# A change to a kernel

A Trainium2 kernel in raw Bass. Each change is traced through the code before it is run; then its result is given, and at the end why.

## The inputs

From the reference program:

~~~python
kernel_name = 'mk_gnn_ffn_d1_gnn_r32_56d0f5'
~~~

The reference program's inputs, by name, type and shape:

~~~text
x: float32 [3125, 256]
src: int32 [53125]
dst: int32 [53125]
L0_gnn_W1a: float32 [256, 512]
L0_gnn_b1a: float32 [512]
L0_gnn_W1b: float32 [512, 512]
L0_gnn_b1b: float32 [512]
L0_gnn_W2a: float32 [512, 512]
L0_gnn_b2a: float32 [512]
L0_gnn_W2b: float32 [512, 256]
L0_gnn_b2b: float32 [256]
L0_gnn_eps1: float32 []
L0_gnn_eps2: float32 []
L0_ffn_Wg: float32 [256, 8]
L0_ffn_bg: float32 [8]
L0_ffn_W1: float32 [8, 256, 512]
L0_ffn_b1: float32 [8, 512]
L0_ffn_W2: float32 [8, 512, 256]
L0_ffn_b2: float32 [8, 256]
~~~

## The kernel

This version passes the check below. Parts that the changes do not touch are left out, as marked.

~~~python
from contextlib import ExitStack
import concourse.bass as bass
from concourse import mybir
F32 = mybir.dt.float32
F32R = mybir.dt.float32r
F16 = mybir.dt.float16
I32 = mybir.dt.int32
U8 = mybir.dt.uint8
ALU = mybir.AluOpType
ACT = mybir.ActivationFunctionType
AX_X = mybir.AxisListType.X
ds = bass.ds
P = 128
LN_EPS = 1e-5
DT = 16
NB = 8
IG = 7
TB = 4
SG = 5
BW = 4
UB = 3
XEARLY = 4
def gnn_moe_kernel(nc, x, src, dst, W1a, b1a, W1b, b1b, W2a, b2a, W2b, b2b, eps1, eps2,
                   Wg, bg, W1, b1, W2, b2, out):
    N, D = x.shape
    H = W1a.shape[1]
    E = Wg.shape[1]
    EDGES = src.shape[0]
    TILES = -(-N // P)
    FULL = N // P
    TAIL = N - FULL * P
    NP = TILES * P
    KD, KH = D // P, H // P
# ... lines 34 to 38 left out
    ATILES = NP // DT
    ITEMS = CHUNKS + ATILES - 1
    IGROUPS = -(-ITEMS // IG)
    ITEMS_PAD = IGROUPS * IG
    IPAD = -(-ITEMS_PAD // 8) * 8
    MC = TILES * DT
    SW = 2 * P
    STRIPS = -(-NP // SW)
    SLAST = NP - (STRIPS - 1) * SW
    BLKS = -(-TILES // BW)
    QG = TILES // SG
# ... lines 50 to 59 left out
    with ExitStack() as ctx:
        def sb(name, shape, dt=F32):
            return ctx.enter_context(nc.sbuf_tensor(name, shape, dt))
        def at(off, name, shape, dt=F32):
            off = -(-off // 32) * 32
            with ExitStack() as s_:
                if off:
                    s_.enter_context(nc.sbuf_tensor(f"{name}_below", [P, off], U8))
                return s_.enter_context(nc.sbuf_tensor(name, shape, dt))
        def S(name):
            return ctx.enter_context(nc.semaphore(name))
        a_d = nc.dram_tensor("a_d", [STRIPS, P, TILES, SW], F32).ap()
        g_d = nc.dram_tensor("g_d", [TILES, P, 2 * H], F32).ap()
        rows_d = nc.dram_tensor("rows_d", [(E * RB + 1) * P, RW], F32).ap()
        w2b = sb("w2b", [P, KH, D])
        b2b_all = sb("b2b_all", [P, D])
        wg = sb("wg", [P, KD, E])
        b1a_c = sb("b1a_c", [P, KH])
        b2a_c = sb("b2a_c", [P, KH])
        b1_c = sb("b1_c", [P, E, KH])
        b1b_c = sb("b1b_c", [P, KH])
        bg_all = sb("bg_all", [P, E])
        scale = sb("scale", [P, 2])
        ident = sb("ident", [P, P])
        ones = sb("ones", [P, P])
        before = sb("before", [P, P])
        expert_id = sb("expert_id", [P, BW, E])
        row_of = sb("row_of", [P, 1])
        region = sb("region", [P, E])
        block_row = sb("block_row", [P, BLOCKS])
        fill = sb("fill", [P, RW])
        stats = sb("stats", [P, TILES, 6])
        mv = sb("mv", [P, TILES, 2])
        ln = sb("ln", [P, 6, TILES])
        per_expert = sb("per_expert", [P, 5, E])
        blocks_i = sb("blocks_i", [P, E], I32)
        ends_i = sb("ends_i", [P, E], I32)
        turns = sb("turns", [P, 2])
        turns_i = sb("turns_i", [P, 1], I32)
        real = sb("real", [P, 1])
        block_expert = sb("block_expert", [P, BLOCKS])
        block_pos = sb("block_pos", [P, 2, BLOCKS])
        block_pos_i = sb("block_pos_i", [P, BLOCKS], I32)
        block_expert_i = sb("block_expert_i", [P, BLOCKS], I32)
        dest = sb("dest", [P, BLOCKS])
# ... lines 105 to 110 stand in the diff
        X2 = STRIP + 2 * TILES * SW * 4 + 18432
        SLOT = 2 * SG * SW * 4
        SLOTS = (X2 - 18432 - 2 * SLOT, X2 - 18432, X2 - 18432 - SLOT)
        assert TILES * 2 * H * 4 <= STRIP and STRIPS % 2 == 1 and 5 * CB * P * 4 <= SLOT and 2 * SLOT <= TILES * SW * 4
        o = 0
        pick_m = [at(o + h * IG * MC * 2, f"pick_m{h}", [P, IG, MC], F16) for h in range(TB)]
        pick_s = [at(o + h * IG * P * 2 + TB * IG * MC * 2, f"pick_s{h}", [P, IG, P], F16) for h in range(TB)]
# ... lines 118 to 124 left out
        begun = at(o, "begun", [P, CB, ATILES], F16)
        o += CB * ATILES * 2
# ... lines 127 to 130 left out
        o += MC * 2
        ones_h = at(o, "ones_h", [P, 2], F16)
        zero = at(o + 32, "zero", [P, 1])
        o += 64
        item_neg = at(o, "item_neg", [P, IPAD])
        o += IPAD * 4
        key_part = at(o, "key_part", [P, IPAD])
# ... lines 138 to 146 stand in the diff
                                      for k, n in enumerate(("edge_s", "edge_d", "e1", "e2", "e3")))
        o += 5 * CB * P * 4
        next_d = at(o, "next_d", [P, CB], I32)
        chunk_id = at(o + 32, "chunk_id", [P, CB])
        span_c = at(o + 64, "span_c", [P, 3, CB])
        o += 128
        item_row = at(o, "item_row", [P, IPAD])
# ... lines 154 to 156 left out
        assert o <= X2
        o = X2 + 20480
        table = at(o, "table", [P, IGROUPS, IG + 1], I32)
        o += IGROUPS * (IG + 1) * 4
        ends = at(o, "ends", [P, ATILES // 2], I32)
        o += ATILES * 2
        assert o <= X2 + TILES * D * 4
        strip = at(STRIP, "strip", [P, 2, TILES, SW], F32R)
        row_i = at(STRIP, "row_i", [P, IPAD], I32)
        row_ends = at(STRIP + IPAD * 4, "row_ends", [P, ATILES])
        xp_f = at(XPO, "xp_f", [P, TILES, 2, D])
        xp = at(XPO, "xp", [P, TILES, 2, D], F32R)
        w1a = at(X2, "w1a", [P, KD, H])
        w1b = at(X2 + KD * H * 4, "w1b", [P, KH, H])
        w2a = at(X2 + (KD + KH) * H * 4, "w2a", [P, KH, H])
        ring = [at(o, f"ring{k}", [P, 2, SG, SW], F32R) for k, o in enumerate(SLOTS)]
        aT = at(Z3, "aT", [P, KD, BW * P])
# ... lines 174 to 182 stand in the diff
        rows = at(Z3 + 8192, "rows", [P, 2, BW, RW])
        gT = at(Z3 + 16448, "gT", [P, BW, KD, P])
        o = Z3 + 20544
        parts = [at(o + k * TILES * E * 4, f"part{k}", [P, TILES, E]) for k in range(7)]
        gates, top, first, second, either, at_, total = parts
        top_i = at(o + 7 * TILES * E * 4, "top_i", [P, TILES, E], mybir.dt.uint32)
        o += 8 * TILES * E * 4
        upto = at(o, "upto", [P, TILES + 1, E])
        o += (TILES + 1) * E * 4
# ... lines 192 to 200 stand in the diff
        b2_all = at(65536, "b2_all", [P, E, D])
        o = 73728
        xb = at(o, "xb", [P, UB, RW])
        o += UB * RW * 4
        yb = at(o, "yb", [P, UB, D])
        o += UB * D * 4
        xbT = at(o, "xbT", [P, KD, P])
        o += KD * P * 4
        w_now = [at(o + u * KD * H * 4, f"w_now{u}", [P, KD, H]) for u in range(UB)]
        o += UB * KD * H * 4
        hbT = [at(o + u * KH * P * 4, f"hbT{u}", [P, KH, P]) for u in range(UB)]
        o += UB * KH * P * 4
        assert o <= STRIP
        psum = ctx.enter_context(nc.psum_tensor("psum", [P, 8 * 512], F32))
        bank = [psum[:, i * 512:(i + 1) * 512] for i in range(8)]
        NWEIGHTS = 13
        edges_in, pad_made, x_in, weights_in, consts = (
            S("edges_in"), S("pad_made"), S("x_in"), S("weights_in"), S("consts"))
        spans_made, cols_made, cols_read, counted, tables_made = (
            S("spans_made"), S("cols_made"), S("cols_read"), S("counted"), S("tables_made"))
        onehots, items_done, bank_free, evac = S("onehots"), S("items_done"), S("bank_free"), S("evac")
        strip_put = [S(f"strip_put{s}") for s in range(STRIPS)]
        stats_made, var_made, root_made, rstd_made, xn_made, xn_hi, xp_made = (
# ... lines 224 to 230 stand in the diff
        gp_in = [S(f"gp_in{q}") for q in range(QG)]
        xs_clear, xs_in, xs_biased = S("xs_clear"), S("xs_in"), S("xs_biased")
        a2T_out, w2b_done, x2_made, x2_var, x2_root, xn2_made, xn2_turned, xn2_out, gate_sum, gate_out = (
            S("a2T_out"), S("w2b_done"), S("x2_made"), S("x2_var"), S("x2_root"), S("xn2_made"), S("xn2_turned"),
            S("xn2_out"), S("gate_sum"), S("gate_out"))
        rows_id, picked, placed, slots_made, ends_made, blocks_made, fill_put = (
            S("rows_id"), S("picked"), S("placed"), S("slots_made"), S("ends_made"), S("blocks_made"), S("fill_put"))
        b2a_in, z_made, z_turned = S("b2a_in"), S("z_made"), S("z_turned")
        scattered = [S(f"scattered{k}") for k in range(2)]
        expert1_in, expert2_in, bias2_in = S("expert1_in"), S("expert2_in"), S("bias2_in")
        block_in = [S(f"block_in{u}") for u in range(UB)]
        bx_turned, bx_out, w_copied, bh, bg_out, by, by_out, dest_made = (
            S("bx_turned"), S("bx_out"), S("w_copied"), S("bh"), S("bg_out"), S("by"), S("by_out"), S("dest_made"))
        block_put = [S(f"block_put{u}") for u in range(UB)]
        out_put = S("out_put")
        dve, act_s, pool_s = S("dve"), S("act_s"), S("pool_s")
        CP = [P] * (CB - 1) + [CLAST]
        def twice(row):
            return row.rearrange("p (i a) -> p i a", a=1).to_broadcast([P, IPAD, 2])
        def tiles_of(b):
# ... lines 251 to 268 stand in the diff
            return QG if s < STRIPS - 2 else 1
        def strips_of(b):
            return range(2 * b, min(2 * b + 2, STRIPS))
        def staged_slot(t):
            return t - DIRECT if DIRECT <= t < FULL else None
        def fill_ends(engine, experts):
            engine.wait_ge(ends_made, 1)
            for e in experts:
                end = engine.value_load(ends_i[0:1, e:e + 1], min_val=e * RB * P, max_val=e * RB * P + N)
                engine.dma_start(rows_d[ds(end, P), :], fill[:, :]).then_inc(fill_put, 16)
# ... lines 279 to 283 left out
        def _(sp):
            C3 = (CB - 1) * P
            sp.wait_ge(pad_made, 3)
            for to, of in ((edge_d, dst), (edge_s, src)):
                sp.dma_start(to[:, 0:CB - 1, :], of[0:C3 * P].rearrange("(b p e) -> p b e", p=P, e=P)).then_inc(edges_in, 16)
                sp.dma_start(to[0:CLAST - 1, CB - 1, :], of[C3 * P:CFULL * P].rearrange("(p e) -> p e", e=P)).then_inc(edges_in, 16)
                sp.dma_start(to[CLAST - 1:CLAST, CB - 1, 0:CTAIL],
                             of[CFULL * P:EDGES].rearrange("(p e) -> p e", p=1)).then_inc(edges_in, 16)
# ... lines 292 to 294 left out
            with nc.allow_non_contiguous_dma(reason="biases as columns, one scalar for all partitions"):
                loads = [
                    (scale[:, 0:1], eps1.rearrange("(a b) -> a b", a=1).to_broadcast([P, 1])),
                    (scale[:, 1:2], eps2.rearrange("(a b) -> a b", a=1).to_broadcast([P, 1])),
# ... lines 299 to 307 left out
                    (b2b_all[:, :], b2b.rearrange("(a n) -> a n", a=1).to_broadcast([P, D])),
                    (bg_all[:, :], bg.rearrange("(a n) -> a n", a=1).to_broadcast([P, E])),
                ]
                assert len(loads) == NWEIGHTS
                for to, of in loads:
                    sp.dma_start(to, of).then_inc(weights_in, 16)
            sp.wait_ge(consts, 19)
            sp.dma_start(rows_d[E * RB * P:(E * RB + 1) * P, :], fill[:, :]).then_inc(fill_put, 16)
            def load_group(L, b, q):
                g = group_of(L, b, q)
                if g >= 3:
                    sp.wait_ge(ring_used, g - 2)
# ... lines 320 to 322 left out
                if width(b) == BW * P:
                    sp.dma_start(ring_of(g)[:, :, :, :].bitcast(F32),
                                 a_d[2 * b:2 * b + 2, :, q * SG:q * SG + SG, :].rearrange("u p s d -> p u s d")).then_inc(ring_in[g % 3], 16)
                else:
                    sp.dma_start(ring_of(g)[:, 0, :, 0:P].bitcast(F32), a_d[2 * b, :, q * SG:q * SG + SG, 0:P]).then_inc(ring_in[g % 3], 16)
            for s in range(STRIPS):
                w = SW if s < STRIPS - 1 else SLAST
                for q in range(parts_of(s)):
                    sp.wait_ge(evac, min((s + 1) * (SW // DT) + 2 * q, ATILES) // 2)
                    ts = slice(q * SG, q * SG + SG) if parts_of(s) > 1 else slice(0, TILES)
                    sp.dma_start(a_d[s, :, ts, 0:w], strip[:, s % 2, ts, 0:w].bitcast(F32)).then_inc(strip_put[s], 16)
# ... lines 334 to 339 left out
            def put_residual(b):
                sp.wait_ge(x2_made, b + 1)
                t0, n = b * BW, len(tiles_of(b))
                if n == BW:
# ... lines 344 to 346 left out
            for L in range(2):
                for b in range(BLKS):
                    for q in range(QG):
                        if group_of(L, b, q) >= 3:
                            load_group(L, b, q)
                        if L == 1 and 1 <= b < BLKS - 1 and q == QG - 1:
                            put_residual(b - 1)
                        if (L, b, q) == (1, 0, 2):
                            sp.wait_ge(ring_used, group_of(1, 0, 0))
                            for j in range(2):
                                sp.wait_ge(g_put[j], 16 * len([t for t in range(DIRECT, FULL) if (t - DIRECT) % 2 == j]))
                            for q_ in range(2, QG):
# ... lines 359 to 365 stand in the diff
                            sp.dma_start(xs[:, 0:FULL, :], x[0:FULL * P, :].rearrange("(t p) d -> p t d", p=P)).then_inc(xs_in, 16)
                            sp.dma_start(xs[0:TAIL, FULL, :], x[FULL * P:N, :]).then_inc(xs_in, 16)
            put_residual(BLKS - 2)
            sp.wait_ge(ring_used, group_of(1, BLKS - 1, 2))
            sp.dma_start(we1[:, :, :, :].rearrange("p e k n -> p (e k) n"),
                         W1.rearrange("e (k p) n -> p (e k) n", p=P)).then_inc(expert1_in, 16)
            sp.wait_ge(ring_used, group_of(1, BLKS - 1, 4))
            sp.dma_start(we2[:, :, :, :].rearrange("p e k n -> p (e k) n"),
                         W2.rearrange("e (k p) n -> p (e k) n", p=P)).then_inc(expert2_in, 16)
            sp.dma_start(b2_all[:, :, :].rearrange("p e d -> p (e d)"),
                         b2.rearrange("e d -> (e d)").rearrange("(a n) -> a n", a=1).to_broadcast([P, E * D])).then_inc(bias2_in, 16)
            put_residual(BLKS - 1)
# ... lines 378 to 387 left out
            for k in range(2):
                sp.wait_ge(scattered[k], 16 * 2 * sum(len(tiles_of(b)) for b in range(k, BLKS, 2)))
# ... lines 390 to 396 left out
        def _(pool):
# ... lines 398 to 402 left out
            pool.iota(chunk_id[:, :], [[P, CB]], base=0, channel_multiplier=1, **f32).then_inc(consts, 1)
            pool.iota(item_h[:, :], [[1, IPAD]], base=0, channel_multiplier=0, **f32).then_inc(consts, 1)
            pool.memset(ones_h[:, :], 1.0).then_inc(consts, 1)
            pool.memset(zero[:, :], 0.0).then_inc(consts, 1)
            pool.iota(item_neg[:, :], [[-512, IPAD]], base=0, channel_multiplier=0, **f32).then_inc(consts, 1)
            pool.iota(item_row[0:1, :], [[1, IPAD]], base=1, channel_multiplier=0, **f32).then_inc(consts, 1)
            pool.iota(col_h[:, :], [[1, MC]], base=0, channel_multiplier=0, **f32).then_inc(consts, 1)
            pool.memset(ones[:, :], 1.0).then_inc(consts, 1)
            pool.memset(ident[:, :], 0.0).then_inc(consts, 1)
            pool.iota(expert_id[:, :, :], [[0, BW], [1, E]], base=0, channel_multiplier=0, **f32).then_inc(consts, 1)
            pool.iota(block_row[:, :], [[P, BLOCKS]], base=0, channel_multiplier=0, **f32).then_inc(consts, 1)
            pool.iota(row_of[:, :], [[1, 1]], base=0, channel_multiplier=1, **f32).then_inc(consts, 1)
            pool.iota(region[:, :], [[RB * P, E]], base=0, channel_multiplier=0, **f32).then_inc(consts, 1)
            pool.memset(fill[:, 0:D], 0.0).then_inc(consts, 1)
            pool.iota(fill[:, D:D + 1], [[1, 1]], base=NP, channel_multiplier=1, **f32).then_inc(consts, 1)
            pool.iota(put_before[:, :, 0:1], [[16, BTURNS], [0, 1]], base=-16, channel_multiplier=0, **f32).then_inc(consts, 1)
            pool.iota(put_before[:, :, 1:UB], [[16, BTURNS], [0, UB - 1]], base=0, channel_multiplier=0, **f32).then_inc(consts, 1)
            pool.wait_ge(consts, 17)
            pool.affine_select(out=ident[:, :], in_=ident[:, :], compare_op=ALU.not_equal, fill=1.0,
# ... lines 422 to 441 stand in the diff
                pool.dma_start(g_d[t, :, :], g_st[:, j, :, :].rearrange("p k n -> p (k n)").bitcast(F32)).then_inc(g_put[j], 16)
            pool.wait_ge(down, TILES)
            pool.memset(xs[:, FULL, :], 0.0).then_inc(xs_clear, 1)
            pool.wait_ge(xs_in, 32)
            pool.tensor_tensor(xs[:, :, :], xs[:, :, :],
                               b2b_all[:, :].rearrange("p (t d) -> p t d", t=1).to_broadcast([P, TILES, D]),
                               ALU.add).then_inc(xs_biased, 1)
            for b in range(BLKS):
                k, n = b % 2, len(tiles_of(b))
                if b >= 2:
                    pool.wait_ge(scattered[k], 16 * 2 * BW * (b // 2))
                else:
                    pool.wait_ge(ring_used, group_of(1, 0, 0))
                pool.iota(rows[:, k, 0:n, D:D + 1], [[P, n], [0, 1]], base=b * BW * P, channel_multiplier=1, **f32).then_inc(rows_id, 1)
                pool.wait_ge(rows_id, b + 1)
                pool.wait_ge(slots_made, b + 1)
                for j, t in enumerate(tiles_of(b)):
# ... lines 459 to 463 left out
            pool.wait_ge(out_put, 16 * BLKS)
            def add_rows(u):
                pool.nop(nofuse=True)
                pool.indirect_dma_start(out[:, :], bass.IndirectOffsetOnAxis(dest_i[:, u:u + 1], 0), yb[:, u, :], None,
                                        bounds_check=N - 1, oob_is_err=False,
                                        compute_op=ALU.add).then_inc(block_put[u], 16)
# ... lines 470 to 488 left out
        def _(act):
# ... lines 490 to 505 left out
            def norm(t):
                act.activation(xp_f[:, t, 1, :], xp_f[:, t, 1, :], ACT.Identity,
                               bias=ln[:, 5, t:t + 1], scale=ln[:, 4, t:t + 1]).then_inc(xn_made, 1)
# ... lines 509 to 512 left out
            for p in range(ATILES // 2):
# ... lines 514 to 519 left out
                act.wait_ge(items_done, act.snap(end, min_val=1, max_val=ITEMS_PAD))
                act.copy(strip[:, s % 2, :, c * DT:(c + 2) * DT].rearrange("p s (t d) -> p t s d", t=2),
                         pair(p).rearrange("p t (s d) -> p t s d", d=DT)).then_inc(evac, 1)
                if p + NB // 2 < ATILES // 2:
                    act.wait_ge(evac, p + 1)
# ... lines 525 to 534 left out
            def take_sums(b):
                act.wait_ge(ring_used, group_of(0, b, QG))
                for f in range(KD):
                    act.copy(aT[:, f, 0:width(b)], bank[(b % 2) * KD + f][:, 0:width(b)]).then_inc(aT_out, 1)
            def relus(b, sem, to, bias, done):
                for m in range(KH):
                    act.wait_ge(sem, b * KH + m + 1)
                    act.activation(to[:, m, 0:width(b)], bank[4 + m][:, 0:width(b)], ACT.Relu, bias=bias[:, m:m + 1]).then_inc(done, 1)
            def round_g(b):
                for j, t in enumerate(tiles_of(b)):
                    act.wait_ge(down, t + 1)
                    n = staged_slot(t)
                    if n is None:
                        act.copy(gp[:, t, 0, :], bank[4 + j]).then_inc(g_hi, 1)
                    else:
                        if n >= 2:
                            act.wait_ge(g_put[n % 2], 16 * (n // 2))
                        act.copy(g_st[:, n % 2, 0, :], bank[4 + j]).then_inc(g_hi, 1)
# ... lines 553 to 560 left out
            def residual(b):
                act.wait_ge(ring_used, group_of(1, b, QG))
                if b:
                    act.wait_ge(w2b_done, b * BW)
# ... lines 565 to 571 left out
            def take_turned(b):
                n = len(tiles_of(b))
                act.wait_ge(xn2_turned, b + 1)
                for h in range(0, n, 2):
                    k = min(2, n - h)
                    act.copy(gT[:, h:h + k, :, :].rearrange("p j k n -> p (j k n)"),
                             bank[(b % 2) * 4 + 2 + h // 2][:, 0:k * D]).then_inc(xn2_out, 1)
# ... lines 579 to 590 left out
            def take_x(m, c):
                act.wait_ge(bx_turned, m * UB + (c + 1))
                act.copy(xbT[:, :, :], bank[3][:, 0:KD * P].rearrange("p (k n) -> p k n", k=KD)).then_inc(bx_out, 1)
# ... lines 594 to 618 left out
        def _(pe):
            HALVES = ((0, 512), (512, IPAD - 512))
            pe.wait_ge(consts, 19)
            pe.wait_ge(spans_made, 1)
            for o_, n in HALVES:
                for b in range(CB):
                    mm = pe.matmul(psum[0:1, 3072 + o_:3072 + o_ + n], ones_h[0:CP[b], 0:1], from_c[0:CP[b], b, o_:o_ + n],
                                   start=(b == 0), stop=(b == CB - 1))
            for b in range(CB):
                mm = pe.matmul(psum[0:1, 3072 + IPAD:3072 + IPAD + ATILES], ones_h[0:CP[b], 0:1], begun[0:CP[b], b, :],
                               start=(b == 0), stop=(b == CB - 1))
            mm.then_inc(counted, 1)
            pe.wait_ge(spans_made, 2)
            for k, of in enumerate((edge_h, edge_k, edge_l)):
                for o_, n in HALVES:
                    for b in range(CB):
                        mm = pe.matmul(psum[:, k * 1024 + o_:k * 1024 + o_ + n], of[0:CP[b], b, :], in_c[0:CP[b], b, o_:o_ + n],
                                       start=(b == 0), stop=(b == CB - 1))
                mm.then_inc(cols_made, 1)
# ... lines 638 to 640 left out
            for g in range(IGROUPS):
# ... lines 642 to 645 left out
                pe.wait_ge(bank_free, pe.snap(turn, min_val=1, max_val=ATILES // 2))
                pe.wait_ge(onehots, g + 1)
                for k in range(IG):
                    off = pe.snap(reg[k], min_val=0, max_val=(NB - 1) * 512)
                    pe.matmul(psum[:, ds(off, MC)], pick_s[h][:, k, :], pick_m[h][:, k, :], start=False, stop=False,
                              skip_group_check=True).then_inc(items_done, 1)
            def sums(L, b, q):
                g, w, pieces = group_of(L, b, q), width(b), (xp, gp)[L]
# ... lines 654 to 672 stand in the diff
                pe.wait_ge(g_lo, b * BW)
                for m in range(KH):
                    for k in range(KD):
                        mm = pe.matmul(bank[4 + m][:, 0:width(b)], w1a[:, k, m * P:m * P + P], aT[:, k, 0:width(b)],
                                       start=(k == 0), stop=(k == KD - 1))
                    mm.then_inc(up, 1)
            def mid_product(b):
                pe.wait_ge(up_out, (b + 1) * KH)
                for m in range(KH):
                    for k in range(KH):
                        mm = pe.matmul(bank[4 + m][:, 0:width(b)], w1b[:, k, m * P:m * P + P], hT[:, k, 0:width(b)],
                                       start=(k == 0), stop=(k == KH - 1))
                    mm.then_inc(mid, 1)
            def down_product(b, js):
                pe.wait_ge(mid_out, (b + 1) * KH)
                for j in js:
                    if b * BW + j >= TILES:
                        continue
# ... lines 691 to 696 stand in the diff
                sums(0, 0, q)
            pe.wait_ge(evac, ATILES // 2)
            pe.wait_ge(weights_in, 16 * NWEIGHTS)
            for b in range(BLKS):
                L, nb = after(0, b)
                if L == 1:
                    pe.wait_ge(aT_out, (b + 1) * KD)
                elif nb >= 2:
                    pe.wait_ge(aT_out, (nb - 1) * KD)
                sums(L, nb, 0)
                up_product(b)
                sums(L, nb, 1)
                mid_product(b)
                if L == 0:
                    sums(L, nb, 2)
                    down_product(b, (0, 1))
                    sums(L, nb, 3)
                    down_product(b, (2, 3))
                    sums(L, nb, 4)
                else:
                    down_product(b, (0,))
                    for q in range(2, QG):
                        pe.wait_ge(gp_in[q], 16)
                        if q == QG - 1:
                            pe.wait_ge(g_lo, TILES)
                        sums(L, nb, q)
            def out_product(b):
                pe.wait_ge(a2T_out, (b + 1) * KH)
                for j, t in enumerate(tiles_of(b)):
                    for k in range(KH):
                        mm = pe.matmul(bank[(b % 2) * 4 + j // 2][:, (j % 2) * D:(j % 2) * D + D], a2T[:, k, j * P:j * P + P],
                                       w2b[:, k, :], start=(k == 0), stop=(k == KH - 1))
                    mm.then_inc(w2b_done, 1)
            def turn_rows(b):
                pe.wait_ge(xn2_made, b + 1)
                for j, t in enumerate(tiles_of(b)):
                    for k in range(KD):
                        mm = pe.transpose(bank[(b % 2) * 4 + 2 + j // 2][:, (j % 2) * D + k * P:(j % 2) * D + k * P + P],
                                          rows[:, b % 2, j, k * P:k * P + P], ident[:, :])
                mm.then_inc(xn2_turned, 1)
            def gate(b):
                n = len(tiles_of(b))
                pe.wait_ge(xn2_out, min((b + 1) * 2, 2 * BLKS - 1))
                for j in range(n):
                    for k in range(KD):
                        mm = pe.matmul(bank[(b % 2) * 4][:, j * E:j * E + E], gT[:, j, k, :], wg[:, k, :],
                                       start=(k == 0), stop=(k == KD - 1))
                mm.then_inc(gate_sum, 1)
            def place(b):
                pe.wait_ge(picked, b + 1)
                n = len(tiles_of(b))
                chosen = either[:, b * BW:b * BW + n, :].rearrange("p t e -> p (t e)")
                to = bank[(b % 2) * 4 + 1]
                pe.matmul(to[:, 0:n * E], before[:, :], chosen, start=True, stop=True)
                pe.matmul(to[:, BW * E:BW * E + n * E], ones[:, :], chosen, start=True, stop=True).then_inc(placed, 1)
            def last_sums(q):
                b = BLKS - 1
# ... lines 754 to 768 stand in the diff
                for f in range(KH):
                    mm = pe.transpose(bank[((BLKS - 1) % 2) * 4 + 1][:, f * P:f * P + P], a2T[:, KH - 1, f * P:f * P + P], ident[:, :])
                mm.then_inc(z_turned, 1)
            for b in range(BLKS - 2):
                if b >= 1:
                    pe.wait_ge(slots_made, b)
# ... lines 775 to 783 left out
            b = BLKS - 2
# ... lines 785 to 787 left out
            for q in range(1, QG - 1):
                last_sums(q)
            turn_rows(b)
            last_sums(QG - 1)
# ... lines 792 to 798 left out
            def turn_x(m, c):
                u = c % UB
                pe.wait_ge(block_in[u], m * 16 + (c // UB + 1) * 16)
                for k in range(KD):
                    mm = pe.transpose(bank[3][:, k * P:k * P + P], xb[:, u, k * P:k * P + P], ident[:, :])
                mm.then_inc(bx_turned, 1)
            def first_product(m, c):
# ... lines 806 to 810 left out
                for q in range(KH):
                    for k in range(KD):
                        mm = pe.matmul(bank[u][:, q * P:q * P + P], w_now[u][:, k, q * P:q * P + P], xbT[:, k, :],
                                       start=(k == 0), stop=(k == KD - 1))
                mm.then_inc(bh, 1)
            def second_product(m, c):
# ... lines 817 to 820 left out
                for k in range(KH):
                    pe.wait_ge(bg_out, m * (UB * KH) + (c * KH + k + 1))
                    mm = pe.matmul(bank[5 + u][:, 0:D], hbT[u][:, k, :], we2[:, ds(e, 1), k, :].rearrange("p e n -> p (e n)"),
                                   start=(k == 0), stop=(k == KH - 1))
                mm.then_inc(by, 1)
# ... lines 826 to 844 left out
        def _(v):
            made = [0]
            def then(ins):
                made[0] += 1
                ins.then_inc(dve, 1)
                v.wait_ge(dve, made[0])
            v.wait_ge(edges_in, 16 * 9)
            v.wait_ge(consts, 7)
# ... lines 853 to 863 left out
            for b in range(CB):
                r = slice(0, CP[b])
                v.tensor_scalar(from_c[r, b, :], item_h[r, :], start_[r, b:b + 1], None, ALU.is_ge)
                ins = v.tensor_scalar(begun[r, b, :], item_h[r, 0:ATILES], first_[r, b:b + 1], None, ALU.is_ge)
# ... lines 868 to 873 left out
            for b0, b1, n in ((0, CB - 1, P), (CB - 1, CB, CLAST)):
# ... lines 875 to 881 left out
                ins = v.tensor_tensor(edge_k[r, bs, :], e3[r, bs, :], edge_d[r, bs, :], ALU.add)
            ins.then_inc(spans_made, 1)
# ... lines 884 to 892 left out
            v.tensor_scalar(table[one, :, IG:IG + 1], table[one, :, IG:IG + 1], 1, None, ALU.add).then_inc(tables_made, 1)
# ... lines 894 to 896 left out
            v.memset(ends[one, ATILES // 2 - 1:ATILES // 2], ITEMS_PAD).then_inc(tables_made, 1)
# ... lines 898 to 905 left out
            def rstd_of(lo, hi, roots, n_roots, made_sem):
# ... lines 907 to 909 left out
                v.tensor_tensor(mean, st[1], st[4], ALU.add)
                v.tensor_tensor(half_gap, st[1], st[4], ALU.subtract)
                then(v.tensor_tensor(veps, st[2], st[5], ALU.add))
                v.tensor_scalar(mean, mean, 0.5, None, ALU.mult)
                then(v.tensor_scalar(half_gap, half_gap, 0.5, None, ALU.mult))
                v.tensor_scalar(veps, veps, 1.0 / D, LN_EPS, ALU.mult, ALU.add)
                then(v.tensor_tensor(half_gap, half_gap, half_gap, ALU.mult))
                v.tensor_tensor(veps, veps, half_gap, ALU.add).then_inc(made_sem, 1)
                v.wait_ge(roots, n_roots)
                then(v.reciprocal(rec, root))
                then(v.tensor_tensor(quo, veps, rec, ALU.mult))
                then(v.tensor_tensor(quo, quo, root, ALU.add))
                then(v.tensor_scalar(quo, quo, 0.5, None, ALU.mult))
                then(v.reciprocal(rstd, quo))
            def onehot_group(i, h):
                def tables(to, of, n):
                    return v.tensor_tensor(to[h][:, :, :].rearrange("p k (c a) -> p k c a", a=2),
                                           of[:, ds(i, IG), :].rearrange("p k (c a) -> p k c a", c=1).to_broadcast([P, IG, n // 2, 2]),
# ... lines 928 to 931 left out
            v.wait_ge(consts, 19)
# ... lines 933 to 935 left out
            with v.Fori(1, IGROUPS // TB) as n:
                v.bn_stats(stats[:, ds(n + (XEARLY - 1), 1), :].rearrange("p t k -> p (t k)"),
                           xp_f[:, ds(n + (XEARLY - 1), 1), 1, :].rearrange("p t d -> p (t d)"))
                for h in range(TB):
                    v.wait_ge(items_done, n * (TB * IG) + (h - TB + 1) * IG)
                    onehot_group(n * (TB * IG) + h * IG, h)
            for g in range(IGROUPS - IGROUPS % TB, IGROUPS):
                v.wait_ge(items_done, (g - TB + 1) * IG)
# ... lines 944 to 950 stand in the diff
            def parts_of_x(ts):
                for t in range(ts[0], ts[-1] + 2):
                    if t in ts:
                        v.wait_ge(xn_made, t + 1)
                        v.tensor_copy(xp[:, t, 0, :], xp_f[:, t, 1, :]).then_inc(xn_hi, 1)
                    if t - 1 in ts:
# ... lines 957 to 984 stand in the diff
                if L == 0:
                    for q in range(1, QG):
                        diag(L, nb, q)
                    L2, nb2 = after(L, nb)
                    diag(L2, nb2, 0)
                    rest_of_g(b)
                else:
                    rest_of_g(b)
                    for q in range(1, QG):
                        diag(L, nb, q)
                    diag(1, 1, 0)
            def add_residual(b):
                if b == 0:
                    v.wait_ge(xs_biased, 1)
                for j, t in enumerate(tiles_of(b)):
                    if j % 2 == 0:
                        v.wait_ge(w2b_done, min(t + 2, TILES))
                    ins = v.tensor_tensor(xs[:, t, :], xs[:, t, :], bank[(b % 2) * 4 + j // 2][:, (j % 2) * D:(j % 2) * D + D], ALU.add)
                ins.then_inc(x2_made, 1)
                v.wait_ge(x2_made, b + 1)
            def norm_block(b):
                ts = tiles_of(b)
                lo, hi = ts[0], ts[-1] + 1
                for t in ts:
                    ins = v.bn_stats(stats[:, t, :], xs[:, t, :])
                then(ins)
                rstd_of(lo, hi, x2_root, b + 1, x2_var)
                if b >= 2:
                    v.wait_ge(scattered[b % 2], 16 * 2 * BW * (b // 2))
                for j, t in enumerate(ts):
                    ins = v.tensor_scalar(rows[:, b % 2, j, 0:D], xs[:, t, :], mv[:, t, 0:1], ln[:, 4, t:t + 1],
                                          ALU.subtract, ALU.mult)
                ins.then_inc(xn2_made, 1)
            def pick_block(b):
                n = len(tiles_of(b))
                t0 = b * BW
                ts = slice(t0, t0 + n)
                v.wait_ge(gate_sum, b + 1)
                ins = v.tensor_tensor(gates[:, ts, :], bank[(b % 2) * 4][:, 0:n * E].rearrange("p (t e) -> p t e", e=E),
                                      bg_all[:, :].rearrange("p (t e) -> p t e", t=1).to_broadcast([P, n, E]), ALU.add)
                ins.then_inc(gate_out, 1)
                v.wait_ge(gate_out, b + 1)
                for t in range(t0, t0 + n):
                    ins = v.max(top[:, t, :], gates[:, t, :])
                then(ins)
                for t in range(t0, t0 + n):
                    ins = v.max_index(top_i[:, t, :], top[:, t, :], gates[:, t, :])
                then(ins)
                then(v.tensor_copy(top[:, ts, :], top_i[:, ts, :]))
                for k, pick in enumerate((first, second)):
                    ins = v.tensor_tensor(pick[:, ts, :], expert_id[:, 0:n, :], top[:, ts, k:k + 1].to_broadcast([P, n, E]),
                                          ALU.is_equal)
                then(ins)
                if b == BLKS - 1:
                    then(v.tensor_tensor(either[:, ts, :], first[:, ts, :], second[:, ts, :], ALU.add))
                    v.tensor_scalar(either[:, FULL, :], either[:, FULL, :], real[:, :], None, ALU.mult).then_inc(picked, 1)
                else:
                    v.tensor_tensor(either[:, ts, :], first[:, ts, :], second[:, ts, :], ALU.add).then_inc(picked, 1)
            def place_block(b):
                n = len(tiles_of(b))
                t0 = b * BW
                ts = slice(t0, t0 + n)
                to = bank[(b % 2) * 4 + 1]
                v.wait_ge(placed, b + 1)
                then(v.tensor_copy(total[:, ts, :], to[:, BW * E:BW * E + n * E].rearrange("p (t e) -> p t e", e=E)))
                for e in range(E):
                    ins = v.tensor_tensor_scan(upto[:, t0 + 1:t0 + n + 1, e], total[:, ts, e], total[:, ts, e],
# ... lines 1052 to 1054 left out
                for pick in (first, second):
                    ins = v.tensor_tensor(pick[:, ts, :], pick[:, ts, :], at_[:, ts, :], ALU.mult)
                then(ins)
                for k, pick in enumerate((first, second)):
                    ins = v.tensor_reduce(slot[:, k, ts], pick[:, ts, :], AX_X, ALU.add)
                then(ins)
                v.tensor_copy(slot_i[:, :, ts], slot[:, :, ts]).then_inc(slots_made, 1)
# ... lines 1062 to 1079 left out
            v.wait_ge(ring_used, group_of(1, b + 1, QG))
            v.tensor_tensor(a2T[:, KH - 1, :], bank[((b + 1) % 2) * 4], b2a_all[:, :], ALU.add).then_inc(z_made, 1)
# ... lines 1082 to 1118 left out
            def prepare(m, c):
                i, u = m * UB + c, c % UB
                v.wait_ge(block_in[u], m * 16 + (c // UB + 1) * 16)
                v.tensor_copy(dest[:, ds(i, 1)], xb[:, u, D:D + 1]).then_inc(dest_made, 1)
# ... lines 1123 to 1126 left out
            def take_y(m, c):
# ... lines 1128 to 1134 left out
                v.tensor_tensor(yb[:, u, :], bank[5 + u][:, 0:D], b2_all[:, ds(e, 1), :].rearrange("p e d -> p (e d)"),
                                ALU.add).then_inc(by_out, 1)
# ... lines 1137 to 1169 left out
~~~

## The check

Each version is built for the chip and then run in the instruction-level simulator with its race detector on. The run must end, and the outputs must be finite and agree with the reference within bounds. A version can fail by a data race, a semaphore race, a deadlock, NaN or inf, wrong values, a read of memory that it has not written, or a refusal by the build. The simulator fills memory that was never written with NaN and refuses most reads of bytes that still belong to an earlier tile.

## Change 1, to the kernel above

~~~diff
--- before.py
+++ after.py
@@ -105,6 +105,10 @@
         dest_i = sb("dest_i", [P, UB], I32)
         put_before = sb("put_before", [P, BTURNS, UB])
         put_upto = sb("put_upto", [P, BLOCKS], I32)
+        ident_r = sb("ident_r", [P, P], F32R)
+        lo_c = sb("lo_c", [P, TILES])
+        def group_of(L, b, q):
+            return (L * BLKS + b) * QG + q
         XPO = DIRECT * 2 * H * 4
         STRIP = XPO + TILES * 2 * D * 4
         Z3 = STRIP
@@ -138,9 +142,9 @@
         o += IPAD * 4
         key, src_low = (at(o + k * IPAD * 4, n, [P, IPAD, 2], F16) for k, n in enumerate(("key", "src_low")))
         o += 2 * IPAD * 4
-        diag_p = at(o, "diag_p", [P, P])
-        ring_first = at(o + 512, "ring_first", [P, 2, SG, SW], F32R)
-        o += 512 + 32 + SLOT
+        diag_p = at(X2 - 2048, "diag_p", [P, BW, P])
+        ring_first = at(o, "ring_first", [P, 2, SG, SW], F32R)
+        o += 32 + SLOT
         assert IPAD * 4 % 32 == 0 and o <= XPO
         o = X2 - 18432
         edge_s, edge_d, e1, e2, e3 = (at(o + k * CB * P * 4, n, [P, CB, P], I32)
@@ -174,9 +178,12 @@
         hT = at(Z3 + 4096, "hT", [P, KH, BW * P])
         h2T = at(Z3 + 12288, "h2T", [P, KH, BW * P])
         g_st = at(Z3 + 20480, "g_st", [P, 2, 2, H], F32R)
-        diag_lo = at(X2 - 4608, "diag_lo", [P, 2, BW, P], F32R)
-        diag_f = at(X2 - 512, "diag_f", [P, P])
-        assert Z3 + 28672 <= SLOTS[0]
+        own1 = at(X2 - 8192, "own1", [P, BW, D], F32R)
+        own2 = at(X2 - 8192, "own2", [P, BW, H], F32R)
+        own = (own1, own2)
+        diag_f = at(Z3 + 28672, "diag_f", [P, P])
+        own_lo = at(Z3 + 28672, "own_lo", [P, H])
+        assert Z3 + 28672 + 4 * H <= SLOTS[0] and SLOTS[1] + SLOT <= X2 - 8192
         gp = at(0, "gp", [P, TILES, 2, H], F32R)
         xs = at(X2, "xs", [P, TILES, D])
         a2T = at(Z3, "a2T", [P, KH, BW * P])
@@ -192,9 +199,8 @@
         slot = at(o, "slot", [P, 2, TILES])
         slot_i = at(o + 224, "slot_i", [P, 2, TILES], I32)
         o += 448
-        b2a_all = at(o, "b2a_all", [P, H])
-        o += H * 4 + 32
-        assert o <= SLOTS[0]
+        assert o <= Z3 + 28672
+        b2a_all = at(SLOTS[group_of(1, BLKS - 1, 0) % 3] + SLOT // 2, "b2a_all", [P, H])
         block_cmp = at(SLOTS[1], "block_cmp", [P, 2, BLOCKS, E])
         we1 = at(0, "we1", [P, E, KD, H])
         we2 = at(32768, "we2", [P, E, KH, D])
@@ -224,7 +230,7 @@
             S("stats_made"), S("var_made"), S("root_made"), S("rstd_made"), S("xn_made"), S("xn_hi"), S("xp_made"))
         ring_in = [S(f"ring_in{s}") for s in range(3)]
         scale_made, diag_sum = S("scale_made"), S("diag_sum")
-        ring_used, diag_made = S("ring_used"), S("diag_made")
+        ring_used, own_made, first_diag, ident_made = S("ring_used"), S("own_made"), S("first_diag"), S("ident_made")
         aT_out, up, up_out, mid, mid_out, down, g_hi, g_lo = (
             S("aT_out"), S("up"), S("up_out"), S("mid"), S("mid_out"), S("down"), S("g_hi"), S("g_lo"))
         g_put = [S(f"g_put{j}") for j in range(2)]
@@ -251,18 +257,16 @@
             return range(b * BW, min(b * BW + BW, TILES))
         def width(b):
             return len(tiles_of(b)) * P
-        def group_of(L, b, q):
-            return (L * BLKS + b) * QG + q
         def after(L, b):
             return (L, b + 1) if b + 1 < BLKS else (L + 1, 0)
         def diag_of(b, q):
             return [t for t in tiles_of(b) if t // SG == q]
-        diag_upto, n_ = {}, 0
+        own_upto, n_ = {}, 0
         for L_ in range(2):
             for b_ in range(BLKS):
                 for q_ in range(QG):
                     n_ += len(diag_of(b_, q_))
-                    diag_upto[L_, b_, q_] = n_
+                    own_upto[L_, b_, q_] = n_
         def ring_of(g):
             return ring[g % 3] if g else ring_first
         def parts_of(s):
@@ -359,7 +363,7 @@
                                 ts = [t for t in range(DIRECT, FULL) if t // SG == q_]
                                 sp.dma_start(gp[:, ts[0]:ts[-1] + 1, :, :].rearrange("p t k n -> p t (k n)").bitcast(F32),
                                              g_d[ts[0]:ts[-1] + 1, :, :].rearrange("t p n -> p t n")).then_inc(gp_in[q_], 16)
-                        if (L, b, q) == (1, 0, 4):
+                        if (L, b, q) == (1, BLKS - 1, 0):
                             sp.dma_start(b2a_all[:, :], b2a.rearrange("(a n) -> a n", a=1).to_broadcast([P, H])).then_inc(b2a_in, 16)
                         if (L, b, q) == (1, 0, 3):
                             sp.wait_ge(xs_clear, 1)
@@ -422,20 +426,21 @@
                                base=0, pattern=[[-1, P]], channel_multiplier=1).then_inc(consts, 1)
             pool.affine_select(out=before[:, :], in_=ones[:, :], compare_op=ALU.is_gt, fill=0.0,
                                base=0, pattern=[[1, P]], channel_multiplier=-1).then_inc(consts, 1)
+            pool.wait_ge(consts, 19)
+            pool.tensor_copy(ident_r[:, :], ident[:, :]).then_inc(ident_made, 1)
             pool.wait_ge(weights_in, 16 * NWEIGHTS)
             pool.tensor_scalar(scale[:, :], scale[:, :], 1.0, None, ALU.add).then_inc(scale_made, 1)
             pool.wait_ge(scale_made, 1)
             pool.wait_ge(ring_in[0], 16)
             for j in range(BW):
                 here = ring_first[:, j // 2, j, (j % 2) * P:(j % 2) * P + P]
-                pool.tensor_scalar(diag_p[:, :], ident[:, :], scale[:, 0:1], None, ALU.mult).then_inc(diag_sum, 1)
+                pool.tensor_scalar(diag_p[:, j, :], ident[:, :], scale[:, 0:1], None, ALU.mult).then_inc(diag_sum, 1)
                 pool.wait_ge(diag_sum, 3 * j + 1)
-                pool.tensor_tensor(diag_p[:, :], diag_p[:, :], here.bitcast(F32), ALU.add).then_inc(diag_sum, 1)
+                pool.tensor_tensor(diag_p[:, j, :], diag_p[:, j, :], here.bitcast(F32), ALU.add).then_inc(diag_sum, 1)
                 pool.wait_ge(diag_sum, 3 * j + 2)
-                pool.tensor_copy(here, diag_p[:, :]).then_inc(diag_sum, 1)
+                pool.tensor_copy(here, diag_p[:, j, :]).then_inc(diag_sum, 1)
                 pool.wait_ge(diag_sum, 3 * j + 3)
-                pool.tensor_tensor(diag_lo[:, 0, j, :], diag_p[:, :], here.bitcast(F32), ALU.subtract).then_inc(diag_made, 1)
-                pool.wait_ge(diag_made, j + 1)
+                pool.tensor_tensor(diag_p[:, j, :], diag_p[:, j, :], here.bitcast(F32), ALU.subtract).then_inc(first_diag, 1)
             for t in range(DIRECT, FULL):
                 j = staged_slot(t) % 2
                 pool.wait_ge(g_lo, t + 1)
@@ -654,19 +659,30 @@
                 F = (KD, KH)[L]
                 base = ((b % 2) * KD, (b % 2) * 4)[L]
                 pe.wait_ge(ring_in[g % 3], 16 * (g // 3 + 1))
-                if diag_of(b, q):
-                    pe.wait_ge(diag_made, diag_upto[L, b, q])
+                at_end = (L, b) == (0, 0)
+                if at_end:
+                    pe.wait_ge(first_diag, BW)
+                elif diag_of(b, q):
+                    pe.wait_ge(own_made, own_upto[L, b, q])
+                def own_rest(j, last):
+                    for f in range(F):
+                        mm = pe.matmul(bank[base + f][:, j * P:j * P + P], own[L][:, j, f * P:f * P + P], ident_r[:, :],
+                                       start=False, stop=last)
+                    return mm
                 for s in range(q * SG, q * SG + SG):
-                    mine = s in tiles_of(b)
+                    mine = s in tiles_of(b) and not at_end
                     for k in range(2):
                         for f in range(F):
-                            last = s == TILES - 1 and k == 1
+                            last = s == TILES - 1 and k == 1 and not mine and not at_end
                             to, of = bank[base + f], pieces[:, s, k, f * P:f * P + P]
                             moving = (ring_of(g)[:, :, s % SG, :] if w == BW * P else ring_of(g)[:, 0, s % SG, 0:P])
-                            mm = pe.matmul(to[:, 0:w], of, moving, start=(s == 0 and k == 0), stop=last and not mine)
-                            if mine:
-                                j = s - b * BW
-                                mm = pe.matmul(to[:, j * P:j * P + P], of, diag_lo[:, (L * BLKS + b) % 2, j, :], start=False, stop=last)
+                            mm = pe.matmul(to[:, 0:w], of, moving, start=(s == 0 and k == 0), stop=last)
+                    if mine:
+                        mm = own_rest(s - b * BW, s == TILES - 1)
+                if at_end and q == QG - 1:
+                    pe.wait_ge(own_made, BW)
+                    for j in range(BW):
+                        mm = own_rest(j, j == BW - 1)
                 mm.then_inc(ring_used, 1)
             def up_product(b):
                 pe.wait_ge(aT_out, (b + 1) * KD)
@@ -691,6 +707,7 @@
                     for k in range(KH):
                         mm = pe.matmul(bank[4 + j], h2T[:, k, j * P:j * P + P], w2a[:, k, :], start=(k == 0), stop=(k == KH - 1))
                     mm.then_inc(down, 1)
+            pe.wait_ge(ident_made, 1)
             pe.wait_ge(evac, (ATILES - NB) // 2 + 1)
             for q in range(QG):
                 pe.wait_ge(xp_made, (q + 1) * SG)
@@ -754,15 +771,14 @@
                 g, to = group_of(1, b, q), bank[(b % 2) * 4]
                 pe.wait_ge(ring_in[g % 3], 16 * (g // 3 + 1))
                 if diag_of(b, q):
-                    pe.wait_ge(diag_made, diag_upto[1, b, q])
+                    pe.wait_ge(own_made, own_upto[1, b, q])
                 for s in range(q * SG, q * SG + SG):
                     mine = s in tiles_of(b)
                     for k in range(2):
-                        last = s == TILES - 1 and k == 1
                         mm = pe.matmul(to, ring_of(g)[:, 0, s % SG, 0:P], gp[:, s, k, :], start=(s == 0 and k == 0),
-                                       stop=last and not mine)
-                        if mine:
-                            mm = pe.matmul(to, diag_lo[:, (BLKS + b) % 2, 0, :], gp[:, s, k, :], start=False, stop=last)
+                                       stop=s == TILES - 1 and k == 1 and not mine)
+                    if mine:
+                        mm = pe.matmul(to, ident_r[:, :], own2[:, 0, :], start=False, stop=s == TILES - 1)
                 mm.then_inc(ring_used, 1)
             def turn_z():
                 pe.wait_ge(z_made, 1)
@@ -944,7 +960,7 @@
                 onehot_group(g * IG, g % TB)
             for t in range(XEARLY + IGROUPS // TB - 1, TILES):
                 v.bn_stats(stats[:, t, :], xp_f[:, t, 1, :])
-            then(v.memset(diag_f[:, 0:1], 0.0))
+            then(v.memset(real[:, :], 0.0))
             rstd_of(0, TILES, root_made, 1, var_made)
             v.scalar_tensor_tensor(out=ln[:, 5, :], in0=mv[:, :, 0], scalar=-1.0, in1=ln[:, 4, :], op0=ALU.mult,
                                    op1=ALU.mult).then_inc(rstd_made, 1)
@@ -957,28 +973,42 @@
                         v.wait_ge(xn_hi, t)
                         v.tensor_tensor(xp[:, t - 1, 1, :], xp_f[:, t - 1, 1, :], xp[:, t - 1, 0, :].bitcast(F32),
                                         ALU.subtract).then_inc(xp_made, 1)
+            def own_term(L, j, t):
+                pieces, to = (xp, gp)[L], own[L][:, j, :]
+                small = own_lo[:, 0:(D, H)[L]]
+                then(v.tensor_scalar(small, pieces[:, t, 1, :].bitcast(F32), lo_c[:, t:t + 1], None, ALU.mult))
+                v.scalar_tensor_tensor(out=to, in0=pieces[:, t, 0, :].bitcast(F32), scalar=lo_c[:, t:t + 1], in1=small,
+                                       op0=ALU.mult, op1=ALU.add).then_inc(own_made, 1)
             def diag(L, b, q):
-                g = group_of(L, b, q)
-                if diag_of(b, q):
+                g, ts = group_of(L, b, q), diag_of(b, q)
+                if ts:
                     v.wait_ge(ring_in[g % 3], 16 * (g // 3 + 1))
-                for t in diag_of(b, q):
+                    if L == 1 and any(staged_slot(t) is not None for t in ts):
+                        v.wait_ge(gp_in[q], 16)
+                for t in ts:
                     j = t - b * BW
                     here = ring_of(g)[:, j // 2, t % SG, (j % 2) * P:(j % 2) * P + P]
+                    v.wait_ge(own_made, own_upto[L, b, q] - len(ts) + ts.index(t))
                     then(v.scalar_tensor_tensor(out=diag_f[:, :], in0=ident[:, :], scalar=scale[:, L:L + 1], in1=here.bitcast(F32),
                                                 op0=ALU.mult, op1=ALU.add))
                     then(v.tensor_copy(here, diag_f[:, :]))
-                    ins = v.tensor_tensor(diag_lo[:, (L * BLKS + b) % 2, j, :], diag_f[:, :], here.bitcast(F32), ALU.subtract)
-                    ins.then_inc(diag_made, 1)
-                    v.wait_ge(diag_made, diag_upto[L, b, q] - len(diag_of(b, q)) + diag_of(b, q).index(t) + 1)
+                    then(v.tensor_tensor(diag_f[:, :], diag_f[:, :], here.bitcast(F32), ALU.subtract))
+                    then(v.tensor_reduce(lo_c[:, t:t + 1], diag_f[:, :], AX_X, ALU.add))
+                    own_term(L, j, t)
             def rest_of_g(b):
                 for j, t in enumerate(tiles_of(b)):
                     n = staged_slot(t)
                     v.wait_ge(g_hi, t + 1)
                     hi, lo = ((gp[:, t, k, :] for k in range(2)) if n is None else (g_st[:, n % 2, k, :] for k in range(2)))
                     v.tensor_tensor(lo, bank[4 + j], hi.bitcast(F32), ALU.subtract).then_inc(g_lo, 1)
-            assert diag_upto[0, 0, 0] == BW
+            assert own_upto[0, 0, 0] == BW
             parts_of_x(range(TILES))
-            v.wait_ge(diag_made, BW)
+            v.wait_ge(xp_made, TILES)
+            v.wait_ge(first_diag, BW)
+            then(v.tensor_reduce(lo_c[:, 0:BW], diag_p[:, :, :], AX_X, ALU.add))
+            for t in range(BW):
+                v.wait_ge(own_made, t)
+                own_term(0, t, t)
             diag(0, 1, 0)
             for b in range(BLKS):
                 L, nb = after(0, b)
~~~

### Trace

1. Hunks in order.
- Allocations: `ident_r`, `lo_c` are new; `group_of` moves up.
- `diag_p` becomes [P, BW, P] at X2-2048; `ring_first` moves down 512 bytes.
- `diag_lo` goes; `own1`, `own2` both start at X2-8192; `diag_f` and `own_lo` both start at Z3+28672.
- `b2a_all` moves to half of a ring slot; its load moves to (1, BLKS-1, 0).
- `diag_made` is replaced by `own_made`, `first_diag`, `ident_made`; `diag_upto` by `own_upto`.
- Pool: copies `ident` to `ident_r`, and leaves four residuals in `diag_p`.
- PE `sums`: the residual product now uses `own[L][:, j]` against `ident_r`; block (0,0) does its four at the end of its last group. `last_sums` uses `own2[:, 0, :]`.
- Vector: zeroes `real` instead of a `diag_f` column; `own_term` is new, `diag` reduces the residual into `lo_c`, and the first four own terms are made before `diag(0, 1, 0)`.

2. Sizes. `aT` takes 4096 bytes (`hT` starts at Z3+4096), so KD=2, D=256; `h2T` and `g_st` give KH=4, H=512. The L=0 branch uses groups 0 to 4 and `sums(0, 0, q)` uses `range(QG)`, so QG=5, TILES=25, BLKS=7, STRIPS=13. SLOT=10240. X2=STRIP+69632. Slots begin at STRIP+30720, +51200 and +40960. `SLOTS[1] + SLOT` = STRIP+61440 = X2-8192, so the assertion holds by equality. Z3+28672+2048 = STRIP+30720 = SLOTS[0], also equal. `own1` is 4096 bytes and `own2` 8192, ending at X2. No refusal from these asserts.

3. Is the algebra right? At L=0 the output is [feature, node]. `own_rest` has stationary `own[L][:, j, f*P...]` = [node, feature] and moving identity, which yields [feature, node] in columns j*P. In `last_sums` stationary identity and moving `own2[:, 0, :]` give [node, feature], as that bank needs. The off-diagonal entries are edge counts and leave no residual if they are exact, so the row sum in `lo_c` is the diagonal residual. `own_term` forms hi*lo_c + lo*lo_c. The meaning is kept.

4. Are the new operands written? `ident_r` is written by Pool after `consts` reaches 19, and PE waits `ident_made` 1. `lo_c[:, 0:BW]` is written after `first_diag` 4; `lo_c[:, t:t+1]` is written before each `own_term`. Vector and Pool operands are in SBUF. Both matmul operands are F32R. Closed.

5. Do `diag_f` and `own_lo`, which share bytes, disturb each other on Vector? In `diag` the reduce that reads `diag_f` goes through `then`, which waits before `small` is written. The next trip begins with `v.wait_ge(own_made, own_upto[L, b, q] - len(ts) + ts.index(t))`, so the reader of `small` is complete before `diag_f` is rewritten. For (0,1,0) that value is 5-1+0=4. Closed by that wait.

6. Are `diag_f` and `own_lo` clear of `strip`? `strip` covers STRIP to STRIP+51200; half 1 starts at STRIP+25600. Bytes STRIP+28672 to +30720 are in half 1, last used by strip 11, whose store reads it after evac 96. The first writer is `own_term(0, 0, 0)`, after `xp_made` 25 and `first_diag` 4. Whether group 0's load follows a wait on `strip_put[11]` stands in left-out lines 320-322 and 334-339. This stays open as a possible fault and is not counted as proven.

7. The residual had two buffers by block parity; now there is one. Does the ring depth protect it? Loading group g waits `ring_used` g-2, so `ring_in` for g proves that groups up to g-3 are finished. In an ordinary case, tile t of block b is read in group 5b + t//5, and the same j in the next block is tile t+4, at least five groups later. For tile 4 (group 5) and tile 8 (block 2, group 11) the distance is 6. The middle of a layer is closed by `sp.wait_ge(ring_used, g - 2)`.

8. Block (0,0) does not follow that rule. Its own terms are read not in group 0 but in group 4:
`if at_end and q == QG - 1: pe.wait_ge(own_made, BW)` and then `own_rest(j, j == BW - 1)` for j=0..3, before `mm.then_inc(ring_used, 1)`. Thus reads of `own1[:, 0, :]` are proven finished only at `ring_used` 5.

The next writer is `diag(0, 1, 0)`. `diag_of(1, 0)` is the tiles of 4..7 with t//5 == 0: tile 4, so j=0. It writes `own1[:, 0, :]`. Its waits: `ring_in[2]` ≥ 32, as g=5 and 16*(5//3+1)=32; `own_made` ≥ 4; its own `dve` counts. The load of group 5 waits `ring_used` ≥ 3, which proves groups 0, 1 and 2 only. `own_made` 4 comes from Vector itself and says nothing of PE.

Is there another edge? The preceding statements on Vector wait `xp_made` 25 and `first_diag` 4, neither incremented by PE. The left-out lines of `load_group` come after its ring wait and cannot be assumed to add `ring_used` 5. Holding Vector for that would need a wait two groups beyond the printed one. So PE may be in groups 3 or 4 when Vector overwrites `own1[:, 0, :]` with the term of tile 4. Schedule: `own_made` reaches 4, PE works on groups 3 and 4 (each 5 tiles × 2 pieces × 2 features of 512-column products), the group 5 load has been free to land since group 2 ended, and Vector's few operations follow. The overlap is unordered and plausible in time. If Vector wins, node tile 0 also receives the wrong tiny correction, probably too small to fail the bounds, so the race is the fault.

9. Boundary between the layers. `own1` and `own2` share X2-8192. Block (0,6) has tile 24 only, j=0, read in group (0*7+6)*5+4=34 at X2-8192 to -7168. Before `rest_of_g(5)`, Vector runs `diag(1, 0, 0)`: group 35, tiles 0..3. It waits for the load of group 35, which waits `ring_used` 33, so groups 0..32 are done but not 34. `own_term(1, 0, 0)` then writes `own2[:, 0, :]` at X2-8192 to -6144, over the operand of group 34. `own_made` 25 is Vector's own count. The previous operations on Vector wait `g_hi` for blocks up to 4, and `down` of block 4 comes before group 34 on PE. This is a second unordered pair of the same kind.

10. `diag_p` at X2-2048 to X2: `own2` j=3 covers it only in layer 1, after Vector's own reduce, completed through `then`. Closed for that pair. Left-out lines 154-156 may place preprocessing data there, which cannot be judged.

11. Does anything deadlock? `own_made` for block 0 needs Pool's `first_diag`, which needs `ring_in[0]` 16 and weights, not PE's ring progress. PE group 4 waits `own_made` 4, which Vector reaches without PE's ring progress. At layer 1, `own_made` for tiles 0..3 needs direct or staged `gp`. DIRECT is not printed as a number, but XPO must hold `ring_first` and the picks, several tiles of 4096 bytes, so tiles 0 to 3 are direct on the printed sizes. No cycle appears.

12. `b2a_all`: group 60 uses slot 0, and width 128 writes only the first half of the ring slot ([:, 0]), so the second half is free. The load is issued after `load_group(1, 6, 0)`, whose wait is `ring_used` 58, so group 57 in that slot is finished. Closed.

13. Weighing: the pairs of steps 8 and 9 have no ordering edge on any schedule, and step 8 is met first: the Vector write of `own1[:, 0, :]` for tile 4 against the PE read at the end of group 4. Step 6 may add another race, earlier, of the same class. The forecast is that the race detector reports a data race on the `own` buffer.

Verdict before the run: it fails with a data race (chance of passing: 5 in 100).

### Result

The version failed with a data race.

~~~text
RaceCondition: Single-core race (core 0)
WRITE(own_lo) without proper synchronization with prior op READ(strip) that updates strip_put11 to 16, but this WRITE only waited on strip_put11 >= 0. The prior op is SDMA packets on HWDGE queue of SP (qSPDynamicHW) engines 0,1,2,3,4,5,6,7,8,9,10,11,12,13,14,15 (#79 on engine 0).
Prior Instruction I-192 :  SP DMACopy wait:S[evac]>=96 out=[dt.float32@a_d_set+9011200:[[6400, 128], [1, 6400]]] in=[dt.float32@strip_set+6400:[[12800, 128], [1, 6400]]] queue=qSPDynamicHW mode=Copy oob_is_err=True cce_op=AluOpType.bypass single_packet=False ant_dge_precooked=True  update:S[strip_put11]+=16
Current Instruction I-11184 : DVE TensorScalarPtr wait:S[own_made]>=0 out=[dt.float32@own_lo_set:[[512, 128], [1, 256]]] in=[dt.float32@xp_set+256:[[12800, 128], [1, 256]], dt.float32@lo_c_set:[[25, 128], [1, 1]]] op0=AluOpType.mult reverse0=False op1=AluOpType.bypass reverse1=False apply_transpose=False is_tensor_scalar_addr=False is_scalar_tensor_tensor=False is_tensor_tensor_scan=False negate_second_output=False  update:S[dve]++1
~~~

## Trying a fix

Step 6 found it: `own_lo` (I-11184) is written over half 1 of `strip`, which I-192 reads for strip 11, without being ordered after `strip_put11` reaching 16. Vector must wait for that store. Steps 8 and 9 also need `ring_used` 5 and 35 before reusing `own`.

~~~diff
--- before.py
+++ after.py
@@ -982,4 +982,6 @@
             def diag(L, b, q):
                 g, ts = group_of(L, b, q), diag_of(b, q)
+                if g in (group_of(0, 1, 0), group_of(1, 0, 0)):
+                    v.wait_ge(ring_used, g)
                 if ts:
                     v.wait_ge(ring_in[g % 3], 16 * (g // 3 + 1))
@@ -1005,4 +1007,5 @@
             parts_of_x(range(TILES))
             v.wait_ge(xp_made, TILES)
+            v.wait_ge(strip_put[STRIPS - 2], 16 * parts_of(STRIPS - 2))
             v.wait_ge(first_diag, BW)
             then(v.tensor_reduce(lo_c[:, 0:BW], diag_p[:, :, :], AX_X, ALU.add))
~~~

The store of strip 11 now ends before `own_lo` or `diag_f` is written. `ring_used` 5 and 35 end groups 4 and 34, neither of which needs Vector work behind these waits, so no deadlock is expected; later reuse is covered by the ring distance. Remaining risks are left-out tensors near X2-8192, the zeroed `real`, and the accumulation group of block (0,0), whose stop is set only on the matmuls of j=3. Chance of passing: 77 in 100.

The patched version passed the check.

The run confirms that the three waits together remove the report (not run on a chip). The `strip_put[11]` wait cures the fault; the `ring_used` waits close steps 8 and 9 by the printed lines, but no run tested them alone. "Vector must wait for that store" is too strong: moving `own_lo` and `diag_f` out of the strip's bytes would also do. Given up: preparing the term of tile 4 before group 4 has ended, and layer 1's terms of tiles 0 to 3 before group 34 has ended. The change's layout and products stay.

## Why change 1 failed

The rule is from the Trainium skill's page "DMA: Bandwidth & Descriptors": of the values of a DMA's semaphore only the full completion increment shows that the DMA has finished, so an engine's later write to bytes that the DMA reads has to be ordered after that count, or after the full count of a later DMA of the same queue on the same SDMA engines. Group 0 fills `ring_first`, outside the strip, and by the message `first_diag` carries no such edge.

Before the change `diag_lo` and `diag_f` lay at X2-4608 and X2-512, above the strip's end at X2-18432. Placement protected them.

A chip could store overwritten counts into `a_d`, so it could be harmed too (not run).

The trace in hindsight. The forecast of a data race was right, but it named the `own` buffer, on the strength of step 8. The reported pair is step 6's, left "open as a possible fault" because of left-out lines; the message settles it.

Step 13 is false in its forecast of a report on the `own` buffer. Step 8's pair does come before step 9's, but the first `own_term` precedes `diag(0, 1, 0)`, so step 6's pair, which step 13 itself calls earlier, is met before both.

Step 12 is false in "group 60 uses slot 0" and "`ring_used` 58": `group_of(1, 6, 0)` is 65, slot 2, waiting for 63, after group 62. Its conclusion survives.

Steps 8 and 9 name further unordered pairs by the printed waits, not run separately. Step 10 rested partly on left-out lines.

To carry over. When a change moves scratch into bytes that an earlier DMA reads or writes, find on each engine the first conflicting compute access under every new name there and check that it is ordered, directly or through another engine, after that DMA's full completion count, or after that of a later DMA of the same queue on the same SDMA engines; a later access to the same bytes may be covered while the first is not.
